# A change to a kernel

A Trainium2 kernel in raw Bass for eight cores. Each change is traced through the code before it is run; then its result is given, and at the end why.

## The inputs

The reference program's inputs, by name, type and shape, before any split over the cores:

~~~text
x: float32 [1, 1024, 128]
ctx_1024: float32 [1, 6404, 128]
g_xattn: float32 [2]
g_ffn: float32 [2]
L0_xattn_Wq: float32 [128, 128]
L0_xattn_Wk: float32 [128, 128]
L0_xattn_Wv: float32 [128, 128]
L0_xattn_gru_wih: float32 [384, 128]
L0_xattn_gru_whh: float32 [384, 128]
L0_xattn_gru_bih: float32 [384]
L0_xattn_gru_bhh: float32 [384]
L0_xattn_slot_norm_w: float32 [128]
L0_xattn_input_norm_w: float32 [128]
L0_ffn_centroids: float32 [64, 128]
L0_ffn_expert_biases: float32 [64]
L0_ffn_Ws_up: float32 [128, 64]
L0_ffn_Ws_down: float32 [64, 128]
L0_ffn_W_up: float32 [64, 128, 64]
L0_ffn_W_down: float32 [64, 64, 128]
L1_xattn_Wq: float32 [128, 1024]
L1_xattn_Wkv: float32 [128, 2048]
L1_xattn_Wo: float32 [1024, 128]
L1_xattn_ln_g: float32 [128]
L1_xattn_ln_b: float32 [128]
L1_ffn_w_router: float32 [128, 8]
L1_ffn_w_gating: float32 [128, 8]
L1_ffn_w_gate: float32 [8, 128, 512]
L1_ffn_w_up: float32 [8, 128, 512]
L1_ffn_w_down: float32 [8, 512, 128]
~~~

## The kernel

This version passes the check below. Parts that the changes do not touch are left out, as marked.

~~~python
import math
import concourse.bass as bass
from concourse import mybir
from contextlib import ExitStack
FP32 = mybir.dt.float32
BF16 = mybir.dt.bfloat16
FP16 = mybir.dt.float16
ALU = mybir.AluOpType
ACT = mybir.ActivationFunctionType
AX = mybir.AxisListType
NCORES = 8
P = 128
D = 128
# ... lines 14 to 16 left out
M = 6404
FULL = M // P
TAIL = M - FULL * P
UT = -(-M // P)
GT = 4
G = -(-UT // GT)
HEADS, DH = 16, 64
# ... lines 24 to 26 left out
HEAD_SCALE = DH ** -0.5
LIFT = 12 * math.log(2.0)
VAL_SCALE = float(2 ** 20)
# ... lines 30 to 35 left out
assert TO == P and T == INNER and CPE == GT
C_WIN, C_WSLOT, C_BIR, C_BIZ, C_BIN, C_BHR, C_BHZ, C_BHN, C_LNG, C_LNB = range(10)
# ... lines 38 to 46 left out
class Chain:
    def __init__(self, eng, sem, base=0):
        self.eng, self.sem, self.n = eng, sem, base
    def __call__(self, ins):
        self.n = self.n + 1
        ins.then_inc(self.sem, 1)
        self.eng.wait_ge(self.sem, self.n)
# ... lines 54 to 60 left out
def build(nc, a, out):
    with ExitStack() as stack:
        k = Core(nc, stack)
        k.x = k.sb("x_rows", [P, TT, D])
        k.cols = k.sb("cols_sb", [P, 10])
# ... lines 66 to 70 left out
        k.qk_scale = k.sb("q_gain_scale", [P, 1])
# ... lines 72 to 76 left out
        k.bsum = k.sb("gru_bias_sum", [P, 2])
        k.zbias_neg = k.sb("gru_z_bias_less", [P, 1])
        k.win_s = k.sb("win_scaled", [P, 1])
        k.o_bias = k.sb("ln_bias_less_gain", [P, 1])
# ... lines 81 to 87 left out
        k.norm_sems = [k.sem(f"own_norm_{n}") for n in ("root", "row", "turned", "ready", "dve")]
        k.ps = stack.enter_context(nc.psum_tensor("ps", [P, 8, 512], FP32))
        k.ld_x, k.ld_small, k.ld_slot_w, k.ld_w0 = (k.sem(f"ld_{n}") for n in ("x", "small", "slot_w", "w0"))
        with ExitStack() as l0:
            k.slots = k.sb("slots_t", [P, T], FP32, l0)
            k.rows = k.sb("ctx_rows", [P, UT, D + 1], FP32, l0)
            k.slot_w = k.sb("slot_w", [P, 9 * D], FP32, l0)
            k.lnr = k.sb("ctx_ln_r", [P, UT], FP32, l0)
            k.lnm = k.sb("ctx_ln_m", [P, UT], FP32, l0)
# ... lines 97 to 112 left out
class Joins:
# ... lines 114 to 155 left out
    def act_copy(self, act, n, odd):
# ... lines 157 to 159 left out
        scale = self.k.cols[:, C_LNG:C_LNG + 1] if self.ROUNDS[n][0] == "vo" else 1.0
# ... lines 161 to 167 left out
    def dve_copy(self, dve, n, odd):
# ... lines 169 to 171 left out
        scale = self.k.cols[:, C_LNG:C_LNG + 1] if self.ROUNDS[n][0] == "vo" else 1.0
        dve.tensor_scalar(into, product, scale, None, ALU.mult).then_inc(self.copied[n], 1)
CHUNKS = [(0, 8), (8, 20), (20, 36), (36, UT)]
R = 4
class SlotQueries:
    def __init__(self, k, scope):
# ... lines 178 to 183 left out
        self.slots_ready, self.sq_pool, self.sq_act, self.q_ps, self.ss, self.log, self.root, self.scaled, self.high, self.low = (
            k.sem(f"sq_{n}") for n in ("slots", "sq_pool", "sq_act", "q_ps", "ss", "log", "root", "scaled", "high", "low"))
    def products(self, pe, it, h, q_bank):
        pe.wait_ge(self.slots_ready, 2 * it + h + 1)
# ... lines 188 to 191 left out
    def square_first(self, pool, it):
        s = self.k.slots[:, half(0)]
        pool.wait_ge(self.slots_ready, 2 * it + 1)
        pool.tensor_tensor(self.t[0][:, half(0)], s, s, ALU.mult).then_inc(self.sq_pool, 1)
    def square_last(self, act, it):
        act.wait_ge(self.slots_ready, 2 * it + 2)
        act.activation(self.t[0][:, half(1)], self.k.slots[:, half(1)], ACT.Square).then_inc(self.sq_act, 1)
    def roots(self, act, it, ss_banks):
        for h in range(2):
# ... lines 201 to 203 left out
            act.activation(self.t[2][:, half(h)], self.t[1][:, half(h)], ACT.Exp, scale=-0.5).then_inc(self.root, 1)
    def scale(self, dve, it, h, q_bank):
        n = 2 * it + h - 1
        dve.wait_ge(self.root, n)
        dve.wait_ge(self.q_ps, n)
        dve.scalar_tensor_tensor(out=self.t[3][:, half(h)], in0=self.k.ps[:, q_bank, :], scalar=self.k.win_s[:, :],
                                 in1=self.t[2][:, half(h)], op0=ALU.mult, op1=ALU.mult).then_inc(self.scaled, 1)
    def highs(self, act, it):
        for h in range(2):
            act.wait_ge(self.scaled, 2 * it + h - 1)
            act.activation(self.qh[:, half(h)], self.t[3][:, half(h)], ACT.Copy).then_inc(self.high, 1)
    def lows(self, dve, it):
        for h in range(2):
            dve.wait_ge(self.high, 2 * it + h - 1)
# ... lines 218 to 228 stand in the diff
    POOL_ROWS = (1, 3, 6, 8, 9, 10, 11)
    def __init__(self, k, scope, q):
        self.k, self.q = k, q
        self.wqv_t = k.sb("slot_wqv_t", [P, 2 * D], FP32, scope)
        self.x_st, self.x_mv = k.sb("n0_stats", [P, TT, 6], FP32, scope), k.sb("n0_mv", [P, TT, 2], FP32, scope)
        self.x_lg, self.x_sc = (k.sb(f"n0_{n}", [P, 2, TT], FP32, scope) for n in ("log", "scale"))
        self.x_ms = k.sb("n0_mean_squares", [P, TT], FP32, scope)
        self.x_rs = k.sb("n0_rms_scale", [P, 3, TT], FP32, scope)
        self.st, self.mv = k.sb("ctx_stats", [P, UT, 6], FP32, scope), k.sb("ctx_mv", [P, UT, 2], FP32, scope)
        self.msq, self.lg, self.recips = (k.sb(f"ctx_{n}", [P, 2, UT], FP32, scope) for n in ("msq", "logs", "root_recips"))
        self.root, self.rms_v = (k.sb(f"ctx_{n}", [P, UT], FP32, scope) for n in ("root", "rms_v"))
        self.mask = k.sb("row_mask", [P, 1], FP32, scope)
        free = k.n_rows[:, :, :, :].rearrange("p t a d -> p (t a d)").bitcast(FP32)
        self.xn = free[:, 4 * INNER:5 * INNER].rearrange("p (c d) -> p c d", d=D)
        self.xr = free[:, 5 * INNER:5 * INNER + TT * D].rearrange("p (i d) -> p i d", d=D)
# ... lines 244 to 253 stand in the diff
            k.sem(f"c_{n}") for n in ("stats", "aggr", "mask", "msq", "roots", "scaled", "ln_scaled", "rows_act", "rows_pool", "turned", "pth", "ptl"))
    SMALL = ("cols", "gates", "cent_t", "bias_e", "rout_w")
    def chunk_of(self, j):
        return [lo <= j < hi for lo, hi in CHUNKS].index(True)
    def tiles_of(self, g):
        return range(GT * g, min(GT * g + GT, UT))
    def bank_of(self, g):
# ... lines 261 to 268 stand in the diff
        sp.dma_start(k.x[:, :, :], a["x"].rearrange("(i p) d -> p i d", p=P)).then_inc(k.ld_x, 16)
        body = a["ctx"][0, 0:FULL * P, :].rearrange("(p j) d -> p j d", j=FULL)
        for c, (lo, hi) in enumerate(CHUNKS):
            hi = min(hi, FULL)
            sp.dma_start(k.rows[:, lo:hi, 0:D], body[:, lo:hi, :]).then_inc(k.ld_ctx[c], 16)
            if c == 0:
                sp.dma_start(k.slot_w[:, :], a["slot_w"]).then_inc(k.ld_slot_w, 16)
                for dst, name in zip((k.cols, k.gates, k.cent, k.bias_e, k.rout), self.SMALL):
# ... lines 277 to 283 stand in the diff
        pool.tensor_copy(k.ident_h[:, :], k.ident[:, :]).then_inc(self.ident_ready, 1)
        chain(pool.memset(self.mask[:, :], 1.0))
        pool.affine_select(out=self.mask[:, :], in_=self.mask[:, :], compare_op=ALU.is_ge,
                           fill=0.0, base=TAIL - P, pattern=[[0, 1]], channel_multiplier=1).then_inc(self.mask_ready, 1)
        pool.wait_ge(self.xr_scaled, 1)
        for i in range(1, TT, 2):
            pool.tensor_scalar(self.xr[:, i, :], k.x[:, i, :], self.x_rs[:, 1, i:i + 1], self.x_rs[:, 2, i:i + 1],
                               ALU.mult, ALU.add).then_inc(self.xr_pool, 1)
        for c in range(2):
            pool.wait_ge(self.scaled, c + 1)
            for j in self.POOL_ROWS:
                if self.chunk_of(j) == c:
                    pool.tensor_scalar(k.rows[:, j, 0:D], k.rows[:, j, 0:D], self.rms_v[:, j:j + 1], 1.0,
                                       ALU.mult, ALU.mult).then_inc(self.rows_pool, 1)
            if c == 0:
# ... lines 299 to 304 stand in the diff
        dve.memset(k.mean_w[:, :], 1.0 / D)
        dve.memset(k.zero_h[:, :], 0.0)
        dve.memset(k.eps5[:, :], 1e-5)
        dve.memset(k.eps6[:, :], SLOT_EPS).then_inc(self.consts, 1)
        dve.memset(k.wvo[:, :, D], 1.0 / D)
        dve.memset(k.rows[:, :, D], VAL_SCALE)
        dve.wait_ge(k.ld_x, 16)
# ... lines 312 to 321 left out
        dve.wait_ge(k.ld_ctx[0], 16)
        self.stats(dve, 0, 4)
        dve.wait_ge(self.x_scaled, 1)
        dve.wait_ge(self.x_root, 2)
        dve.tensor_tensor(self.x_rs[:, 1, :], self.x_sc[:, 0, :], self.x_rs[:, 0, :], ALU.mult)
        dve.tensor_tensor(self.x_rs[:, 2, :], self.x_sc[:, 1, :], self.x_rs[:, 0, :], ALU.mult).then_inc(self.xr_scaled, 1)
        self.stats(dve, 4, 8)
# ... lines 329 to 335 stand in the diff
        dve.tensor_scalar(q.t[0][:, half(1)], k.ps[:, self.XR_BANK + 1, :], 1.0, None, ALU.mult).then_inc(self.xr_last, 1)
        self.stats(dve, 10, 20)
        self.squares(dve, 1)
        dve.wait_ge(self.win_ready, 1)
        for h in range(2):
            dve.wait_ge(self.q_high, h + 1)
# ... lines 342 to 348 stand in the diff
        for j in range(lo, hi):
            dve.wait_ge(self.stats_done, j + 1)
            dve.bn_aggr(self.mv[:, j, :], self.st[:, j, :]).then_inc(self.aggr_done, 1)
    def squares(self, dve, c):
        lo, hi = CHUNKS[c]
        msq, mv = self.msq, self.mv
        dve.wait_ge(self.aggr_done, hi)
        self.chain(dve.tensor_tensor(msq[:, 0, lo:hi], mv[:, lo:hi, 0], mv[:, lo:hi, 0], ALU.mult))
# ... lines 357 to 412 stand in the diff
        pe.wait_ge(self.consts, 1)
        keep_awake(k, pe, self.Q_BANK, 24)
        pe.wait_ge(self.ident_ready, 1)
        for h in range(2):
            pe.wait_ge(self.xr_act, 2 * h + 2)
            pe.wait_ge(self.xr_pool, 2 * h + 2)
            for i in range(4 * h, 4 * h + 4):
# ... lines 420 to 436 left out
    def turn(self, pe, g):
        ts = self.tiles_of(g)
# ... lines 439 to 441 left out
        for s, j in enumerate(ts):
            ins = pe.transpose(self.k.ps[:, self.bank_of(g), tile(s)], self.k.rows[:, j, 0:D], self.k.ident[:, :])
        ins.then_inc(self.turned, 1)
    def tensor_step(self, pe, j):
        if j in self.TURNS:
            self.turn(pe, self.TURNS[j])
        elif j in self.SLOTS:
            h = self.SLOTS[j]
# ... lines 450 to 453 left out
    def bank_free(self, pe, j):
        pe.wait_ge(self.low_done, 2 + sum(step < j for step in self.TURNS))
        halves_before = sum(step < j for step in self.SLOTS)
        if halves_before:
            pe.wait_ge(self.q.slots_ready, halves_before)
    def scalar(self, act):
        k, q, ps = self.k, self.q, self.k.ps
        self.act_chain = chain = Chain(act, self.a_ch)
# ... lines 462 to 478 left out
        act.wait_ge(k.ld_small, 16 * len(self.SMALL))
        act.activation(k.wqk[:, :], ps[:, self.W_BANK, 0:D], ACT.Copy, scale=k.cols[:, C_WSLOT:C_WSLOT + 1]).then_inc(self.w_copied, 1)
        self.roots(act, 0)
        act.wait_ge(self.scaled, 1)
        self.scaled_rows(act, [j for j in range(8) if j not in self.POOL_ROWS])
# ... lines 484 to 491 left out
        act.activation(k.wvi[:, :], ps[:, self.W_BANK, 0:3 * D], ACT.Copy, scale=k.cols[:, C_WIN:C_WIN + 1]).then_inc(self.w_copied, 1)
    def roots(self, act, c):
        lo, hi = CHUNKS[c]
        act.wait_ge(self.msq_ready, c + 1)
        self.act_chain(act.activation(self.lg[:, :, lo:hi], self.msq[:, :, lo:hi], ACT.Ln))
        act.activation(self.recips[:, :, lo:hi], self.lg[:, :, lo:hi], ACT.Exp, scale=-0.5)
        act.activation(self.root[:, lo:hi], self.lg[:, 0, lo:hi], ACT.Exp, scale=0.5).then_inc(self.roots_done, 1)
    def scaled_rows(self, act, js):
        for j in js:
            act.activation(self.k.rows[:, j, 0:D], self.k.rows[:, j, 0:D], ACT.Copy, scale=self.rms_v[:, j:j + 1]).then_inc(self.rows_act, 1)
    def high(self, act, g):
        ts = self.tiles_of(g)
# ... lines 504 to 509 stand in the diff
        if j - 2 in self.SLOTS:
            h = self.SLOTS[j - 2]
            act.wait_ge(self.xn_turned, h + 1)
# ... lines 513 to 522 stand in the diff
    whh = [k.slot_w[:, D * (6 + n):D * (7 + n)] for n in range(3)]
    qh, ql, e, el, t, slots_ready = sq.qh, sq.ql, sq.e, sq.el, sq.t, sq.slots_ready
    LEAD = 3
    LAST_CUT = 608
    def cut(j):
        return 0 if j < UT - 2 else LAST_CUT
    mx, nb, sums, rec = (k.sb(f"slot_{n}", [P, R, 1], FP32, scope) for n in ("mx", "nb", "sums", "rec"))
    vh, vl = (k.sb(n, [P, R, D + 1], FP16, scope) for n in ("slot_vh", "slot_vl"))
# ... lines 531 to 539 left out
    u_dve, u_act, ut_ps, ut_sb, r_ps, z_ps, n_ps, r_ready, z_ready, zh_ready, rh_ready, n_ready, g_dve, own_turned = (
        k.sem(f"sg_{n}") for n in ("u_dve", "u_act", "ut_ps", "ut_sb", "r_ps", "z_ps", "n_ps", "r", "z", "zh", "rh", "n", "dve", "own_turned"))
    joins, opening = Joins(k, scope), Opening(k, scope, sq)
    ACC = 4
    acc = [ps[:, ACC + i // 3, (D + 1) * (i % 3):(D + 1) * (i % 3) + D + 1] for i in range(TT)]
    AWAKE_OWN = 6
    AWAKE, AWAKE_GATES = 9, 10
    OWN_CUT = UT - 3
# ... lines 548 to 555 stand in the diff
                {3 + 6 * n: LN_COUNT[0] + LN_COUNT[1] + n for n in range(LN_COUNT[2])})
    def own_only(it):
        return it == LAST
    def tiles(it):
        return range(1 if own_only(it) else TT)
    def halves(it):
        return [slice(0, TO)] if own_only(it) else [half(0), half(1)]
    def gates_before(it):
# ... lines 564 to 575 left out
    def ln_row(it, j):
        return LN_ROWS[it].get(j)
    def ln_turn(it, j):
        return LN_TURNS[it].get(j)
    def ln_bank(it):
        return 5 if own_only(it) else 7
    with nc.Block() as block:
        @block.sync
        def _(sp):
            opening.load(sp, a)
# ... lines 586 to 592 left out
        def _(pe):
            opening.tensor(pe)
            for it in range(NITER):
                n0, own = it * UT, own_only(it)
                if it:
                    sq.products(pe, it, 0, 2)
                    for h in range(2):
                        sq.mean_squares(pe, it, h, h)
                    sq.products(pe, it, 1, 3)
                def scores(j):
# ... lines 603 to 605 left out
                    if not it and j % GT == 0:
                        pe.wait_ge(opening.low_done, j // GT + 1)
                    if j == 0 and it:
                        for h in range(2):
                            pe.wait_ge(sq.high, 2 * it + h - 1)
# ... lines 611 to 613 left out
                        for h in range(2):
                            pe.wait_ge(sq.low, 2 * it + h + 1)
# ... lines 616 to 618 left out
                    for h in range(2):
                        if j == 0:
                            pe.wait_ge(sq.low, h + 1)
# ... lines 622 to 668 left out
                        pe.matmul(ps[:, ACC + n, :], k.zero_h[:, 0:P], k.zero_h[:, :], start=True, stop=False, skip_group_check=True)
                if it:
                    zero_sums()
                width = halves(it)[0].stop
                def gate(bank, n, h, of_slots, first, stop):
                    lhs, rhs = (whh[n], slots) if of_slots else (wvi[:, n * D:n * D + D], t[4])
                    return pe.matmul(ps[:, bank + h, 0:width], lhs, rhs[:, halves(it)[h]], start=first, stop=stop)
                def early_gates(j):
# ... lines 677 to 682 stand in the diff
                    scores(j)
                if not it:
                    pe.wait_ge(opening.xr_copied, 1)
                    pe.wait_ge(opening.xr_last, 1)
                    pe.wait_ge(opening.w_copied, 2)
                    zero_sums()
                if own:
                    for j in range(UT + 1):
# ... lines 691 to 698 left out
                        turn_ln(ln_turn(it, j))
# ... lines 700 to 713 left out
                else:
                    for j in range(UT):
# ... lines 716 to 722 left out
                        if not it and (j in opening.TURNS or j in opening.SLOTS or ln_turn(it, j) is not None):
                            opening.bank_free(pe, j)
                            if sum(step < j for step in LN_STEPS[0]):
                                pe.wait_ge(nt_done, sum(step < j for step in LN_STEPS[0]))
                            opening.tensor_step(pe, j)
                        turn_ln(ln_turn(it, j))
# ... lines 729 to 753 left out
            pe.wait_ge(slots_ready, 2 * NITER + 1)
            pe.transpose(ps[:, 0, 0:P], slots[:, 0:TO], k.ident[:, :]).then_inc(own_turned, 1)
        @block.scalar
        def _(act):
            opening.scalar(act)
            for it in range(NITER):
                n0, own = it * UT, own_only(it)
                if it:
                    act.preload_act_table_set("natural_log_exp_and_others")
                    sq.square_last(act, it)
                    sq.roots(act, it, (0, 1))
                    sq.highs(act, it)
                def turned_ln(n):
                    if n is None:
                        return
                    act.wait_ge(nt_ps, n + 1)
                    act.activation(k.n_t[:, n, :, :], ps[:, ln_bank(it), 0:2 * P].rearrange("p (a n) -> p a n", a=2),
                                   ACT.Copy).then_inc(nt_done, 1)
                def ln_high(n):
                    if n is not None:
                        act.wait_ge(opening.ln_scaled, opening.chunk_of(n) + 1)
                        act.activation(k.n_rows[:, n, 0, :], k.rows[:, n, 0:D], ACT.Identity, bias=k.lnm[:, n:n + 1],
                                       scale=k.lnr[:, n:n + 1]).then_inc(nh_ready, 1)
# ... lines 777 to 783 left out
                def rows_high(j):
                    act.wait_ge(rec_ready, n0 + j + 1)
                    act.activation(vh[:, j % R, :], k.rows[:, j, :], ACT.Copy, scale=rec[:, j % R, :]).then_inc(vh_ready, 1)
                if own:
                    for j in range(UT + 1):
                        if j < UT:
                            exps(j)
                        if j >= 1:
                            rows_high(j - 1)
                        turned_ln(ln_turn(it, j - 3))
                    for odd in range(2):
                        joins.act_copy(act, 0, odd)
# ... lines 796 to 801 stand in the diff
                        ln_high(ln_row(it, j))
                act.preload_act_table(ACT.Sigmoid)
                if it == 0:
                    act.activation(k.tg[:, :], k.gates[:, :], ACT.Tanh)
                r, z, hn_r, n_t, u_t, z_not = t
                g0, width = gates_before(it), halves(it)[0].stop
                last = len(halves(it)) - 1
                def new(h, at):
                    act.wait_ge(rh_ready, g0 + h + 1)
                    act.activation(ps[:, GR + h, 0:width], hn_r[:, at], ACT.Tanh, bias=k.cols[:, C_BIN:C_BIN + 1]).then_inc(n_ready, 1)
# ... lines 812 to 821 left out
                for h, at in enumerate(halves(it)):
                    act.wait_ge(r_ps, g0 + h + 1)
                    act.activation(r[:, at], ps[:, GR + h, 0:width], ACT.Sigmoid, bias=k.bsum[:, 0:1]).then_inc(r_ready, 1)
# ... lines 825 to 827 left out
                    act.activation(z[:, at], ps[:, GZ + h, 0:width], ACT.Sigmoid, bias=k.bsum[:, 1:2]).then_inc(z_ready, 1)
                    if h:
                        act.activation(z_not[:, at], ps[:, GZ + h, 0:width], ACT.Sigmoid, bias=k.zbias_neg[:, :], scale=-1.0).then_inc(zn_act, 1)
# ... lines 831 to 837 left out
        def _(pool):
            opening.gpsimd(pool)
            for it in range(NITER):
                n0, own = it * UT, own_only(it)
                def ln_low(n):
# ... lines 843 to 846 left out
                    pool.wait_ge(opening.ln_scaled, opening.chunk_of(n) + 1)
                    pool.tensor_scalar(n32[:, :], k.rows[:, n, 0:D], k.lnr[:, n:n + 1], k.lnm[:, n:n + 1],
                                       ALU.mult, ALU.add).then_inc(n32_ready, 1)
                    pool.wait_ge(n32_ready, n + 1)
                    pool.wait_ge(nh_ready, n + 1)
                    pool.tensor_tensor(k.n_rows[:, n, 1, :], n32[:, :], k.n_rows[:, n, 0, :], ALU.subtract).then_inc(nl_ready, 1)
                for j in range(UT):
                    q = j % R
                    if own:
                        if j >= R:
                            pool.wait_ge(pv_done, n0 + j - R + 1)
                        if j % 2 == 0:
                            pool.wait_ge(exp_done, n0 + j + 1)
                            pool.tensor_tensor(el[:, q, 0:TO], e[:, q, 0:TO], top(e[:, q, 0:TO]), ALU.subtract).then_inc(el_pool, 1)
# ... lines 861 to 865 left out
                        pool.tensor_scalar(v32[:, :], k.rows[:, j, :], rec[:, q, :], None, ALU.mult).then_inc(v32_ready, 1)
                        pool.wait_ge(v32_ready, j + 1)
                        pool.wait_ge(vh_ready, n0 + j + 1)
                        pool.tensor_tensor(vl[:, q, :], v32[:, :], vh[:, q, :], ALU.subtract).then_inc(vl_ready, 1)
                        continue
                    pool.wait_ge(exp_done, n0 + j + 1)
                    if j >= R:
# ... lines 873 to 878 stand in the diff
                    if h == 0:
                        pool.tensor_scalar(t[5][:, at], t[1][:, at], -1.0, 1.0, ALU.mult, ALU.add).then_inc(zn_pool, 1)
                    pool.tensor_tensor(t[3][:, at], t[1][:, at], slots[:, at], ALU.mult).then_inc(zh_ready, 1)
                if not own:
                    sq.square_first(pool, it + 1)
        @block.vector
        def _(dve):
            m_chain, g_chain = Chain(dve, m_dve), Chain(dve, g_dve)
            opening.vector(dve)
            for it in range(NITER):
                n0, own = it * UT, own_only(it)
                if own:
                    dve.tensor_scalar(joins.bias[:, :], k.o_bias[:, :].to_broadcast([P, D]), 1.0, None, ALU.mult).then_inc(joins.bias_ready, 1)
                if it:
                    for h in range(2):
                        sq.scale(dve, it, h, 2 + h)
                    sq.lows(dve, it)
                def shift(j):
# ... lines 897 to 901 left out
                    dve.tensor_scalar(nb[:, q, :], mx[:, q, :], -1.0, LIFT, ALU.mult, ALU.add).then_inc(nb_ready, 1)
                def scaled(j):
                    q = j % R
                    dve.wait_ge(exp_done, n0 + j + 1)
                    if j >= R:
                        dve.wait_ge(pv_done, n0 + j - R + 1)
                    dve.reciprocal(rec[:, q, :], sums[:, q, :]).then_inc(rec_ready, 1)
                    if own:
                        if j % 2:
                            dve.tensor_tensor(el[:, q, 0:TO], e[:, q, 0:TO], top(e[:, q, 0:TO]), ALU.subtract).then_inc(el_dve, 1)
                        return
# ... lines 913 to 918 stand in the diff
                                             in1=vh[:, q, :], op0=ALU.mult, op1=ALU.subtract).then_inc(vl_ready, 1)
                def turned_ln(n):
                    if n is None:
                        return
                    dve.wait_ge(nt_ps, n + 1)
                    dve.tensor_scalar(k.n_t[:, n, :, :], ps[:, ln_bank(it), 0:2 * P].rearrange("p (a n) -> p a n", a=2),
                                      1.0, None, ALU.mult).then_inc(nt_done, 1)
                def own_rows_low(j):
# ... lines 927 to 929 left out
                    dve.scalar_tensor_tensor(out=vl[:, q, :], in0=k.rows[:, j, :], scalar=rec[:, q, :],
                                             in1=vh[:, q, :], op0=ALU.mult, op1=ALU.subtract).then_inc(vl_last, 1)
                ahead = 2 if own else 1
                for j in range(ahead):
                    shift(j)
                for j in range(UT):
                    if own:
                        scaled(j)
# ... lines 938 to 949 stand in the diff
                    own_rows_low(UT - 1)
                r, z, hn_r, zh, u_t, z_not = t
                n_t = zh
                g0, width = gates_before(it), halves(it)[0].stop
                def denominators(n):
                    if own:
                        dve.wait_ge(pv_done, n0 + UT)
# ... lines 957 to 961 left out
                    g_chain(dve.tensor_scalar(den[:, 0, of], sums_n, SLOT_EPS * VAL_SCALE, None, ALU.add))
# ... lines 963 to 985 left out
                def new_slots(h):
# ... lines 987 to 989 left out
                    dve.tensor_tensor(slots[:, at], ps[:, GR + h, 0:width], zh[:, at], ALU.add).then_inc(slots_ready, 1)
                for h, at in enumerate(halves(it)):
# ... lines 992 to 994 left out
                    g_chain(dve.scalar_tensor_tensor(out=hn_r[:, at], in0=ps[:, GH + h, 0:width],
                                                     scalar=k.cols[:, C_BHN:C_BHN + 1], in1=r[:, at],
                                                     op0=ALU.add, op1=ALU.mult))
# ... lines 998 to 1000 left out
                    dve.tensor_tensor(hn_r[:, at], ps[:, GN + h, 0:width], hn_r[:, at], ALU.add).then_inc(rh_ready, 1)
# ... lines 1002 to 1006 left out
            dve.scalar_tensor_tensor(out=k.x[:, 0, :], in0=ps[:, 0, 0:P], scalar=k.tg[:, 0:1], in1=k.x[:, 0, :],
                                     op0=ALU.mult, op1=ALU.add)
class OwnNorm:
    CHAINED = 4
    def __init__(self, k, scope, use):
# ... lines 1012 to 1014 left out
        self.mv = k.sb(f"n{use}_mv", [P, 2], FP32, scope)
        self.sc = k.sb(f"n{use}_sc", [P, 2], FP32, scope)
        self.root = k.sb(f"n{use}_root", [P, 1], FP32, scope)
        self.root_ready, self.row_ready, self.turned, self.ready, self.d_ch = k.norm_sems
    def vector(self, dve):
        chain, k, mv, sc = Chain(dve, self.d_ch, self.CHAINED * (self.use - 1)), self.k, self.mv, self.sc
        chain(dve.bn_stats(self.st[:, :], k.x[:, 0, :]))
        chain(dve.bn_aggr(mv[:, :], self.st[:, :]))
        dve.wait_ge(self.root_ready, self.use)
        chain(dve.reciprocal(sc[:, 0:1], self.root[:, :]))
        chain(dve.scalar_tensor_tensor(out=sc[:, 1:2], in0=mv[:, 0:1], scalar=-1.0, in1=sc[:, 0:1], op0=ALU.mult, op1=ALU.mult))
        dve.tensor_scalar(self.xn[:, :], k.x[:, 0, :], sc[:, 0:1], sc[:, 1:2], ALU.mult, ALU.add).then_inc(self.row_ready, 1)
# ... lines 1027 to 1031 left out
    def scalar(self, act, bank, after=ACT.Exp):
        act.wait_ge(self.d_ch, self.CHAINED * (self.use - 1) + 2)
        act.activation(self.root[:, :], self.mv[:, 1:2], ACT.Sqrt, bias=self.k.eps5[:, :]).then_inc(self.root_ready, 1)
# ... lines 1035 to 1037 left out
class FirstExperts:
    UP, TURN, Y = 0, 4, 6
    AHEAD = 4
    def __init__(self, k, scope):
        self.k = k
        self.groups = [range(c, min(c + GT, CH0)) for c in range(0, CH0, GT)]
# ... lines 1044 to 1047 left out
    def cols(self, g):
        return slice(0, len(self.groups[g]) * P)
    def up(self, pe, g):
# ... lines 1051 to 1055 left out
        out = self.k.ps[:, self.UP + g % self.AHEAD, self.cols(g)].rearrange("p (c n) -> p c n", n=P)
# ... lines 1057 to 1081 left out
    def scalar(self, act):
        ps, n = self.k.ps, len(self.groups)
        def inner(g):
# ... lines 1085 to 1087 left out
            act.activation(self.inner[:, g % 2, self.cols(g)], ps[:, self.UP + g % self.AHEAD, self.cols(g)], ACT.Silu).then_inc(self.in_ready, 1)
        def turned(g):
# ... lines 1090 to 1092 left out
            act.activation(self.ht[:, g % 2, self.cols(g)], ps[:, self.TURN + g % 2, self.cols(g)], ACT.Copy).then_inc(self.ht_ready, 1)
# ... lines 1094 to 1098 left out
    def vector(self, dve):
        for g, cs in enumerate(self.groups):
# ... lines 1101 to 1104 left out
            h, inner = (m[:, g % 2, self.cols(g)].rearrange("p (e f) -> p e f", f=F0) for m in (self.h, self.inner))
# ... lines 1106 to 1108 left out
def first_ffn(k, scope, a):
# ... lines 1110 to 1115 left out
    aff_ready, e_ready, zero, d_ch = (k.sem(f"top_{n}") for n in ("aff", "exp", "zero", "dve"))
    NORM_BANK, AFF_BANK = 6, 7
    aff = ps[:, AFF_BANK, 0:E0]
    with nc.Block() as block:
# ... lines 1120 to 1133 left out
        def _(act):
            norm.scalar(act, NORM_BANK, ACT.Silu)
            act.wait_ge(d_ch, 1)
# ... lines 1137 to 1140 left out
        def _(dve):
            norm.vector(dve)
            chain = Chain(dve, d_ch)
            dve.wait_ge(aff_ready, 1)
            chain(dve.tensor_tensor(biased[:, :], aff, k.bias_e[:, :], ALU.add))
# ... lines 1146 to 1149 left out
            chain(dve.scalar_tensor_tensor(out=x.cw[:, 0:E0], in0=sig[:, :], scalar=1.0, in1=rest[:, :], op0=ALU.add, op1=ALU.mult))
            chain(dve.tensor_reduce(total[:, 0:1], x.cw[:, 0:E0], AX.X, ALU.add))
            dve.wait_ge(zero, 1)
            chain(dve.tensor_scalar(x.cw[:, E0:E0 + 1], total[:, 0:1], 2e-8, None, ALU.add))
# ... lines 1154 to 1156 left out
            dve.scalar_tensor_tensor(out=k.x[:, 0, :], in0=ps[:, x.Y, 0:D], scalar=total[:, 1:2], in1=k.x[:, 0, :],
                                     op0=ALU.mult, op1=ALU.add)
class SecondExperts:
# ... lines 1160 to 1196 left out
    def vector(self, dve):
# ... lines 1198 to 1204 left out
        def summed(e):
# ... lines 1206 to 1210 left out
            return dve.scalar_tensor_tensor(out=k.x[:, 0, :], in0=k.ps[:, self.Y + e % 2, 0:D], scalar=self.cw[:, e:e + 1],
                                            in1=k.x[:, 0, :], op0=ALU.mult, op1=ALU.add).then_inc(self.summed, 1)
# ... lines 1213 to 1217 left out
def second_ffn(k, scope, out):
# ... lines 1219 to 1226 left out
    lg_ready, x_ready, e_ready, d_ch, out_done = (k.sem(f"soft_{n}") for n in ("lg", "x", "exp", "dve", "out"))
    NORM_BANK, LOGIT_BANK = 6, 7
    lg = ps[:, LOGIT_BANK, 0:2 * E1].rearrange("p (g e) -> p g e", g=2)
    with nc.Block() as block:
# ... lines 1231 to 1246 left out
        def _(dve):
            norm.vector(dve)
            chain = Chain(dve, d_ch)
            dve.wait_ge(lg_ready, 1)
            chain(dve.tensor_reduce(mx[:, :], lg, AX.X, ALU.max))
            dve.tensor_tensor(logit[:, :, :], lg, mx[:, :].unsqueeze(2).to_broadcast([P, 2, E1]),
                              ALU.subtract).then_inc(x_ready, 1)
            dve.wait_ge(e_ready, 1)
            chain(dve.tensor_reduce(total[:, 0, :], prob[:, :, :], AX.X, ALU.add))
# ... lines 1256 to 1259 left out
            chain(dve.tensor_reduce(cs[:, 0:1], prod[:, :], AX.X, ALU.add))
            chain(dve.tensor_scalar(cs[:, 0:1], cs[:, 0:1], 1e-9, None, ALU.add))
# ... lines 1262 to 1270 left out
def cross_attention(k, scope):
# ... lines 1272 to 1277 left out
    runmax = k.sb("run_max", [P, HEADS, G], FP32, scope)
# ... lines 1279 to 1304 left out
    MAXIMA = [[(h, g) for h in hs for g in range(G)] for hs in HEAD_GROUPS]
# ... lines 1306 to 1324 left out
    side_ready, side_free, kz_ready, qh_ready, ql_ready, o_copied, o_done, y_ch, d_ch = (
        k.sem(f"x_{n}") for n in ("side_ready", "side_free", "kz", "qh", "ql", "o_copied", "o_done", "y", "dve"))
    NORM_BANK, Q_BANK = 7, 0
    with nc.Block() as block:
        @block.tensor
        def _(pe):
# ... lines 1331 to 1338 left out
            def side(use):
# ... lines 1340 to 1343 left out
                if kind == "max":
                    h, g = MAXIMA[n][m]
                    q = q0h[:, tile(h)]
                    lo, hi = g * GT, min(g * GT + GT, FULL)
                    ins = pe.matmul(o[:, 0:(hi - lo) * P].rearrange("p (t n) -> p t n", n=P), q, k.n_t[:, lo:hi, 0, :],
                                    start=True, stop=True)
                    if g == G - 1:
                        at = (hi - lo) * P
                        ins = pe.matmul(o[:, at:at + TAIL], q, k.n_t[:, FULL, 0, P - TAIL:P], start=True, stop=True)
# ... lines 1353 to 1408 left out
        def _(act):
            norm.scalar(act, NORM_BANK)
            for n in range(NG):
                act.wait_ge(qk_ps, n + 1)
                for dst, done in ((q0h, q0h_done), (q0, q0_done)):
                    act.activation(dst[:, cols_of(n)], ps[:, Q_BANK + n, 0:width(n)], ACT.Copy, scale=k.qk_scale[:, :]).then_inc(done, 1)
# ... lines 1415 to 1437 left out
        def _(pool):
            for u in range(STEPS):
                if not is_dve(u):
# ... lines 1441 to 1444 left out
                    pool.tensor_tensor(el[:, q, 0:w], e[:, q, 0:w], top(e[:, q, 0:w]), ALU.subtract).then_inc(pool_low, 1)
        @block.vector
        def _(dve):
            chain, y_chain = Chain(dve, d_ch), Chain(dve, y_ch)
            norm.vector(dve)
            def low_exps(u):
                if u < STEPS and is_dve(u):
# ... lines 1452 to 1455 left out
                    dve.tensor_tensor(el[:, q, 0:w], e[:, q, 0:w], top(e[:, q, 0:w]), ALU.subtract).then_inc(dve_low, 1)
            def side(use):
# ... lines 1458 to 1460 left out
                if kind == "max":
                    h, g = MAXIMA[n][m]
                    keys = (FULL - g * GT) * P + TAIL if g == G - 1 else GT * P
                    dve.tensor_reduce(runmax[:, h, g:g + 1], ps[:, bank(use), 0:keys], AX.X, ALU.max).then_inc(side_free, 1)
                elif kind == "shift":
                    dve.wait_ge(q0_done, n + 1)
                    dve.tensor_tensor(q2[:, 0:w], q0[:, cols_of(n)], ps[:, bank(use), 0:w], ALU.subtract).then_inc(side_free, 1)
                else:
# ... lines 1469 to 1471 left out
                    for i, h in enumerate(hs):
                        y_chain(dve.scalar_tensor_tensor(out=k.o_const[:, :], in0=o[:, i, 0:D], scalar=o_rec[:, h:h + 1],
                                                         in1=k.o_const[:, :], op0=ALU.mult, op1=ALU.add))
                    dve.sem_inc(side_free, 1)
            def spread(n):
# ... lines 1477 to 1479 left out
                dve.tensor_scalar(kz[:, hs, :], cmax[:, hs].unsqueeze(2).to_broadcast([P, len(HEAD_GROUPS[n]), D]),
                                  -LIFT, 1.0 / D, ALU.add, ALU.mult).then_inc(kz_ready, 1)
            def low(n):
                dve.wait_ge(qh_ready, n + 1)
                w = width(n)
                dve.tensor_tensor(ql[:, n % 2, 0:w], q2[:, 0:w], qh[:, n % 2, 0:w], ALU.subtract).then_inc(ql_ready, 1)
# ... lines 1486 to 1502 left out
            dve.scalar_tensor_tensor(out=k.x[:, 0, :], in0=k.o_const[:, :], scalar=k.tg[:, 2:3], in1=k.x[:, 0, :],
                                     op0=ALU.mult, op1=ALU.add)
def kernel(**inputs):
# ... lines 1506 to 1514 left out
    arrays = {
        "ctx": np.ascontiguousarray(a["ctx_1024"]),
        "cols": np.ascontiguousarray(np.stack(
# ... lines 1518 to 1549 left out
~~~

## The check

Each version is built for the chip and then run in the instruction-level simulator with its race detector on. The run must end, and the outputs must be finite and agree with the reference within bounds. A version can fail by a data race, a semaphore race, a deadlock, NaN or inf, wrong values, a read of memory that it has not written, or a refusal by the build. The simulator fills memory that was never written with NaN and refuses most reads of bytes that still belong to an earlier tile.

## Change 1, to the kernel above

~~~diff
--- before.py
+++ after.py
@@ -218,11 +218,11 @@
             dve.tensor_tensor(self.ql[:, half(h)], self.t[3][:, half(h)], self.qh[:, half(h)], ALU.subtract).then_inc(self.low, 1)
 class Opening:
     HEAD = {0: 2, 1: 7}
-    TURNS = {0: 2, 4: 3, 8: 4, **{13 + 4 * n: 5 + n for n in range(G - 5)}}
-    SLOTS = {3: 0, 7: 1}
-    STATS = {**{n: (20 + 2 * n, 22 + 2 * n) for n in range(8)}, **{12 + n: (36 + 2 * n, min(38 + 2 * n, UT)) for n in range(8)}}
-    SQUARES, ROOTS, SCALES = {7: 2, 19: 3}, {8: 2, 20: 3}, {9: 2, 21: 3}
-    LN_SCALES = {1: 0, 5: 1, 10: 2, 22: 3}
+    TURNS = {0: 2, 5: 3, **{9 + 4 * n: 4 + n for n in range(G - 4)}}
+    SLOTS = {3: 0, 44: 1}
+    STATS = {**{n: (20 + 3 * n, min(23 + 3 * n, 36)) for n in range(6)}, **{6 + n: (36 + n, 37 + n) for n in range(UT - 36)}}
+    SQUARES, ROOTS, SCALES = {5: 2, 20: 3}, {6: 2, 21: 3}, {7: 2, 22: 3}
+    LN_SCALES = {1: 0, 3: 1, 9: 2, 24: 3}
     SMALL_STEP = 2
     BANK = 7
     XR_BANK, W_BANK, Q_BANK = 4, 6, 0
@@ -244,10 +244,10 @@
         k.ld_ctx = [k.sem(f"ld_ctx{c}") for c in range(len(CHUNKS))]
         (self.consts, self.ident_ready, self.x_stats, self.x_aggr, self.x_root, self.x_scaled, self.xn_ready, self.xn_turned, self.ms_ready,
          self.xr_scaled, self.xr_act, self.xr_pool, self.xr_turned, self.xr_copied, self.xr_last, self.q_ps, self.q_high, self.win_ready,
-         self.d_ch, self.a_ch, self.p_ch) = (
+         self.small_ready, self.d_ch, self.a_ch, self.p_ch) = (
             k.sem(n) for n in ("consts", "ident", "x_stats", "x_aggr", "x_root", "x_scaled", "xn_ready", "xn_turned", "ms_ready",
                                "xr_scaled", "xr_act", "xr_pool", "xr_turned", "xr_copied", "xr_last", "pro_q_ps", "pro_q_high", "win_ready",
-                               "pro_dve", "pro_act", "pro_pool"))
+                               "small", "pro_dve", "pro_act", "pro_pool"))
         self.w_turned, self.wt_ready, self.w_ps, self.w_copied = (k.sem(f"sw_{n}") for n in ("turned", "wt", "ps", "copied"))
         (self.stats_done, self.aggr_done, self.mask_ready, self.msq_ready, self.roots_done, self.scaled, self.ln_scaled, self.rows_act, self.rows_pool,
          self.turned, self.high_done, self.low_done) = (
@@ -261,8 +261,8 @@
         return self.HEAD.get(g, self.BANK)
     def rows_at(self, j):
         for step, g in self.TURNS.items():
-            if g >= 3 and j in (step - 3, step - 2):
-                return self.tiles_of(g)[2 * (j - step + 3):2 * (j - step + 3) + 2]
+            if g >= 3 and 0 <= j - step + GT < len(self.tiles_of(g)):
+                return self.tiles_of(g)[j - step + GT:j - step + GT + 1]
         return ()
     def load(self, sp, a):
         k = self.k
@@ -277,7 +277,8 @@
                     sp.dma_start(dst[:, :], a[name]).then_inc(k.ld_small, 16)
         sp.dma_start(k.rows[:, FULL, 0:D], a["ctx"][0, M - P:M, :]).then_inc(k.ld_ctx[-1], 16)
     def gpsimd(self, pool):
-        k, chain = self.k, Chain(pool, self.p_ch)
+        k = self.k
+        self.pool_chain = chain = Chain(pool, self.p_ch)
         chain(pool.memset(k.ident[:, :], 0.0))
         chain(pool.affine_select(out=k.ident[:, :], in_=k.ident[:, :], compare_op=ALU.not_equal, fill=1.0,
                                  base=0, pattern=[[-1, P]], channel_multiplier=1))
@@ -299,6 +300,24 @@
                 for i in range(TT):
                     pool.tensor_scalar(self.xn[:, i, :], k.x[:, i, :], self.x_sc[:, 0, i:i + 1], self.x_sc[:, 1, i:i + 1],
                                        ALU.mult, ALU.add).then_inc(self.xn_ready, 1)
+    def gpsimd_step(self, pool, j):
+        if j in self.SQUARES:
+            self.squares_beside(pool, self.SQUARES[j])
+        if j in self.SCALES:
+            self.scales(pool, self.pool_chain, self.SCALES[j])
+        if j in self.LN_SCALES:
+            self.ln_scales(pool, self.LN_SCALES[j])
+        if j == self.SMALL_STEP:
+            pool.wait_ge(self.k.ld_small, 16 * len(self.SMALL))
+            self.small(pool)
+    def squares_beside(self, pool, c):
+        lo, hi = CHUNKS[c]
+        msq, mv = self.msq, self.mv
+        pool.wait_ge(self.aggr_done, hi)
+        pool.tensor_scalar(msq[:, 1, lo:hi], mv[:, lo:hi, 1], 1e-5, None, ALU.add)
+        self.pool_chain(pool.tensor_tensor(msq[:, 0, lo:hi], mv[:, lo:hi, 0], mv[:, lo:hi, 0], ALU.mult))
+        self.pool_chain(pool.tensor_tensor(msq[:, 0, lo:hi], msq[:, 0, lo:hi], mv[:, lo:hi, 1], ALU.add))
+        pool.tensor_scalar(msq[:, 0, lo:hi], msq[:, 0, lo:hi], 1e-6, None, ALU.add).then_inc(self.msq_ready, 1)
     def vector(self, dve):
         k, q, chain = self.k, self.q, Chain(dve, self.d_ch)
         self.chain = chain
@@ -329,7 +348,7 @@
         self.squares(dve, 0)
         dve.wait_ge(k.ld_small, 16 * len(self.SMALL))
         dve.tensor_scalar(k.win_s[:, :], k.cols[:, C_WIN:C_WIN + 1], SLOT_SCALE, None, ALU.mult).then_inc(self.win_ready, 1)
-        self.scales(dve, 0)
+        self.scales(dve, chain, 0)
         dve.wait_ge(k.ld_ctx[1], 16)
         self.stats(dve, 8, 10)
         dve.wait_ge(self.xr_turned, 2)
@@ -342,7 +361,7 @@
             dve.scalar_tensor_tensor(out=q.ql[:, half(h)], in0=k.ps[:, self.Q_BANK + h, :], scalar=k.win_s[:, :],
                                      in1=q.qh[:, half(h)], op0=ALU.mult, op1=ALU.subtract).then_inc(q.low, 1)
         self.low(dve, 0)
-        self.scales(dve, 1)
+        self.scales(dve, chain, 1)
     def stats(self, dve, lo, hi):
         for j in range(lo, hi):
             dve.bn_stats(self.st[:, j, :], self.k.rows[:, j, 0:D]).then_inc(self.stats_done, 1)
@@ -357,56 +376,51 @@
         dve.tensor_scalar(msq[:, 1, lo:hi], mv[:, lo:hi, 1], 1e-5, None, ALU.add)
         dve.scalar_tensor_tensor(out=msq[:, 0, lo:hi], in0=msq[:, 0, lo:hi], scalar=1e-6, in1=mv[:, lo:hi, 1],
                                  op0=ALU.add, op1=ALU.add).then_inc(self.msq_ready, 1)
-    def scales(self, dve, c):
+    def scales(self, eng, chain, c):
         lo, hi = CHUNKS[c]
-        dve.wait_ge(self.roots_done, c + 1)
+        eng.wait_ge(self.roots_done, c + 1)
         if hi == UT:
-            dve.wait_ge(self.mask_ready, 1)
-            self.chain(dve.tensor_tensor(self.recips[:, 0, FULL:UT], self.recips[:, 0, FULL:UT], self.mask[:, :], ALU.mult))
-        dve.tensor_scalar(self.rms_v[:, lo:hi], self.recips[:, 0, lo:hi], VAL_SCALE, None, ALU.mult).then_inc(self.scaled, 1)
-    def ln_scales(self, dve, c):
+            eng.wait_ge(self.mask_ready, 1)
+            chain(eng.tensor_tensor(self.recips[:, 0, FULL:UT], self.recips[:, 0, FULL:UT], self.mask[:, :], ALU.mult))
+        eng.tensor_scalar(self.rms_v[:, lo:hi], self.recips[:, 0, lo:hi], VAL_SCALE, None, ALU.mult).then_inc(self.scaled, 1)
+    def ln_scales(self, pool, c):
         k, (lo, hi) = self.k, CHUNKS[c]
-        dve.scalar_tensor_tensor(out=k.lnr[:, lo:hi], in0=self.recips[:, 1, lo:hi], scalar=1.0 / VAL_SCALE,
-                                 in1=self.root[:, lo:hi], op0=ALU.mult, op1=ALU.mult)
-        self.chain(dve.tensor_tensor(k.lnm[:, lo:hi], self.mv[:, lo:hi, 0], self.recips[:, 1, lo:hi], ALU.mult))
-        ins = dve.tensor_scalar(k.lnm[:, lo:hi], k.lnm[:, lo:hi], -1.0, 1.0, ALU.mult, ALU.add)
+        pool.wait_ge(self.roots_done, c + 1)
+        pool.tensor_scalar(k.lnr[:, lo:hi], self.recips[:, 1, lo:hi], 1.0 / VAL_SCALE, None, ALU.mult)
+        self.pool_chain(pool.tensor_tensor(k.lnm[:, lo:hi], self.mv[:, lo:hi, 0], self.recips[:, 1, lo:hi], ALU.mult))
+        ins = pool.tensor_tensor(k.lnr[:, lo:hi], k.lnr[:, lo:hi], self.root[:, lo:hi], ALU.mult)
         if hi == UT:
-            self.chain(ins)
-            for v in (k.lnr[:, FULL:UT], k.lnm[:, FULL:UT], k.rows[:, FULL, D:D + 1]):
-                ins = dve.tensor_tensor(v, v, self.mask[:, :], ALU.mult)
+            self.pool_chain(ins)
+            for v in (k.lnr[:, FULL:UT], k.rows[:, FULL, D:D + 1]):
+                pool.tensor_tensor(v, v, self.mask[:, :], ALU.mult)
+        ins = pool.tensor_scalar(k.lnm[:, lo:hi], k.lnm[:, lo:hi], -1.0, 1.0, ALU.mult, ALU.add)
+        if hi == UT:
+            self.pool_chain(ins)
+            ins = pool.tensor_tensor(k.lnm[:, FULL:UT], k.lnm[:, FULL:UT], self.mask[:, :], ALU.mult)
         ins.then_inc(self.ln_scaled, 1)
-    def small(self, dve):
+    def small(self, pool):
         k = self.k
-        self.chain(dve.tensor_tensor(k.bsum[:, :], k.cols[:, C_BIR:C_BIZ + 1], k.cols[:, C_BHR:C_BHZ + 1], ALU.add))
-        dve.tensor_scalar(k.qk_scale[:, :], k.cols[:, C_LNG:C_LNG + 1], HEAD_SCALE, None, ALU.mult)
-        self.chain(dve.tensor_tensor(k.o_bias[:, :], k.cols[:, C_LNB:C_LNB + 1], k.cols[:, C_LNG:C_LNG + 1], ALU.subtract))
-        dve.tensor_scalar(k.zbias_neg[:, :], k.bsum[:, 1:2], -1.0, None, ALU.mult)
+        pool.tensor_scalar(k.qk_scale[:, :], k.cols[:, C_LNG:C_LNG + 1], HEAD_SCALE, None, ALU.mult)
+        self.pool_chain(pool.tensor_tensor(k.bsum[:, :], k.cols[:, C_BIR:C_BIZ + 1], k.cols[:, C_BHR:C_BHZ + 1], ALU.add))
+        pool.tensor_tensor(k.o_bias[:, :], k.cols[:, C_LNB:C_LNB + 1], k.cols[:, C_LNG:C_LNG + 1], ALU.subtract)
+        pool.tensor_scalar(k.zbias_neg[:, :], k.bsum[:, 1:2], -1.0, None, ALU.mult).then_inc(self.small_ready, 1)
     def low(self, dve, g):
         ts = self.tiles_of(g)
         at = slice(P * ts[0], P * (ts[-1] + 1))
         dve.wait_ge(self.high_done, g + 1)
         dve.scalar_tensor_tensor(out=self.k.ptl[:, at], in0=self.k.ps[:, self.bank_of(g), 0:len(ts) * P], scalar=1.0 / VAL_SCALE,
                                  in1=self.k.pth[:, at], op0=ALU.mult, op1=ALU.subtract).then_inc(self.low_done, 1)
-    def vector_shifted(self, dve, j):
+    def vector_gap(self, dve, j):
         if j == 0:
             self.low(dve, 1)
         elif j - 3 in self.TURNS:
             self.low(dve, self.TURNS[j - 3])
-    def vector_step(self, dve, j):
         if j in self.STATS:
             lo, hi = self.STATS[j]
             c = self.chunk_of(lo)
             if lo == CHUNKS[c][0]:
                 dve.wait_ge(self.k.ld_ctx[c], 16 * (1 + (c == len(CHUNKS) - 1)))
             self.stats(dve, lo, hi)
-        if j in self.SQUARES:
-            self.squares(dve, self.SQUARES[j])
-        if j in self.SCALES:
-            self.scales(dve, self.SCALES[j])
-        if j in self.LN_SCALES:
-            self.ln_scales(dve, self.LN_SCALES[j])
-        if j == self.SMALL_STEP:
-            self.small(dve)
     def tensor(self, pe):
         k, q, ps = self.k, self.q, self.k.ps
         w = k.slot_w
@@ -504,6 +518,11 @@
         act.wait_ge(self.turned, g + 1)
         act.activation(self.k.pth[:, P * ts[0]:P * (ts[-1] + 1)], self.k.ps[:, self.bank_of(g), 0:len(ts) * P], ACT.Copy,
                        scale=1.0 / VAL_SCALE).then_inc(self.high_done, 1)
+    def scalar_gap(self, act, j):
+        js = self.rows_at(j)
+        if js:
+            act.wait_ge(self.scaled, self.chunk_of(js[0]) + 1)
+            self.scaled_rows(act, js)
     def scalar_step(self, act, j):
         if j - 2 in self.TURNS:
             self.high(act, self.TURNS[j - 2])
@@ -513,10 +532,9 @@
             act.activation(self.k.slots[:, half(h)], self.k.ps[:, self.BANK, :], ACT.Copy).then_inc(self.q.slots_ready, 1)
         if j in self.ROOTS:
             self.roots(act, self.ROOTS[j])
-        js = self.rows_at(j)
-        if js:
-            act.wait_ge(self.scaled, self.chunk_of(js[0]) + 1)
-            self.scaled_rows(act, js)
+        if j == max(self.LN_SCALES) + 1:
+            act.wait_ge(self.ln_scaled, len(CHUNKS))
+            act.wait_ge(self.small_ready, 1)
 def slot_attention(k, scope, sq, a):
     nc, ps, slots = k.nc, k.ps, k.slots
     wvi = k.wvi
@@ -548,8 +566,8 @@
     GR, GZ, GN, GH = 0, 2, 4, 6
     GATES_BESIDE = {UT - 2: (GZ, 1), UT - 1: (GR, 0)}
     LAST = NITER - 1
-    LN_EARLY = 10
-    LN_ROWS = ({32 + 2 * n - 2: n for n in range(LN_EARLY)}, {UT * n // (UT - LN_EARLY): LN_EARLY + n for n in range(UT - LN_EARLY)}, {})
+    LN_EARLY = 20
+    LN_ROWS = ({10 + 2 * n: n for n in range(LN_EARLY)}, {UT * n // (UT - LN_EARLY): LN_EARLY + n for n in range(UT - LN_EARLY)}, {})
     LN_STEPS = ([], [s for s in range(5, 48)])
     LN_COUNT = (len(LN_STEPS[0]), len(LN_STEPS[1]), UT - len(LN_STEPS[0]) - len(LN_STEPS[1]))
     LN_TURNS = ({s: n for n, s in enumerate(LN_STEPS[0])}, {s: LN_COUNT[0] + n for n, s in enumerate(LN_STEPS[1])},
@@ -677,6 +695,8 @@
                     if j in GATES_BESIDE:
                         bank, n = GATES_BESIDE[j]
                         pe.wait_ge(exp_done, n0 + j + 1)
+                        if not it:
+                            pe.wait_ge(sq.slots_ready, 2)
                         for h in range(len(halves(it))):
                             gate(bank, n, h, True, True, False)
                 for j in range(LEAD):
@@ -796,6 +816,8 @@
                 else:
                     for j in range(UT):
                         exps(j)
+                        if not it:
+                            opening.scalar_gap(act, j)
                         rows_high(j)
                         if not it:
                             opening.scalar_step(act, j)
@@ -873,6 +895,8 @@
                         pool.wait_ge(pv_done, n0 + j - R + 1)
                     at = slice(cut(j), T)
                     pool.tensor_tensor(el[:, q, at], e[:, q, at], top(e[:, q, at]), ALU.subtract).then_inc(el_ready, 1)
+                    if not it:
+                        opening.gpsimd_step(pool, j)
                     ln_low(ln_row(it, j))
                 for h, at in enumerate(halves(it)):
                     pool.wait_ge(z_ready, gates_before(it) + h + 1)
@@ -913,6 +937,9 @@
                     if cut(j):
                         at = slice(0, cut(j))
                         dve.tensor_tensor(el[:, q, at], e[:, q, at], top(e[:, q, at]), ALU.subtract)
+                    if not it:
+                        opening.vector_gap(dve, j)
+                    turned_ln(ln_turn(it, j - 2))
                     dve.wait_ge(rec_ready, n0 + j + 1)
                     dve.wait_ge(vh_ready, n0 + j + 1)
                     dve.scalar_tensor_tensor(out=vl[:, q, :], in0=k.rows[:, j, :], scalar=rec[:, q, :],
@@ -938,12 +965,7 @@
                     if j + ahead < UT:
                         shift(j + ahead)
                     if not own:
-                        if not it:
-                            opening.vector_shifted(dve, j)
-                        turned_ln(ln_turn(it, j - 2))
                         scaled(j)
-                        if not it:
-                            opening.vector_step(dve, j)
                     elif j > OWN_CUT:
                         own_rows_low(j - 1)
                 if own:
~~~

### Trace

**Step 1, the hunks.**
- Schedule: `TURNS`, `SLOTS`, `STATS`, `SQUARES`, `ROOTS`, `SCALES` and `LN_SCALES` get new steps.
- Semaphores: `small_ready`, with name "small", is added.
- `rows_at`: one tile per step, four steps before each turn.
- `gpsimd`: the Chain is kept as `pool_chain`. `gpsimd_step` and `squares_beside` are new.
- `vector`: `scales` takes an engine and a chain.
- `ln_scales` and `small` move to Pool. `vector_gap` joins the low halves and the statistics.
- Act: `scalar_gap` stands before `rows_high`, with waits on `ln_scaled` and `small_ready` at one step.
- `LN_EARLY` goes 10 to 20, and rows start at step 10.
- PE: a wait for `slots_ready` 2 at the gates beside.
- DVE: the gap and `turned_ln` move inside `scaled`.

**Step 2, the numbers.** M = 6404 gives FULL = 50, TAIL = 4, UT = 51, G = 13. `TURNS` is 0:2, 5:3, 9:4, 13:5, and so on to 41:12, so groups 2 to 12 each appear once. `STATS` covers (20,23) to (35,36) at steps 0 to 5, then tiles 36 to 50 at steps 6 to 20, with no hole. The DMA wait keys on `lo == CHUNKS[c][0]`: lo = 20 at step 0 and lo = 36 at step 6, both present. The latter waits for 32, which covers body and tail row. The semaphore tuple gains one target and one string in the same place, so the unpacking matches.

**Step 3, row scaling.** Group 3 (step 5) gives steps 1 to 4, tiles 12 to 15. Group 4 gives steps 5 to 8, tiles 16 to 19. Group 12 at step 41 has three tiles, so steps 37 to 39 give 48 to 50. The windows are disjoint and the order ascends. The count waited for in `turn` is in left-out lines, but the order of `rows_act` increments is unchanged. Tile 12 needs `scaled` 2, from the DVE opening. Tile 20 at step 9 needs 3, from Pool step 7. Tile 36 at step 25 needs 4, from Pool step 22. Each is earlier than its use.

**Step 4, can the chunk 2 chain close on itself?** Act step 6 waits `msq_ready` 3, from Pool step 5. Pool waits `aggr_done` 36, from DVE gap 5. That gap needs `exp_done` 6, already issued by Act at `exps(5)`, and vh of tile 4. DVE also passed `shift(6)`, whose scores PE issues with LEAD 3 at about step 3. Nothing returns to Act step 6. Chunk 3 is alike: DVE gap 20, Pool 20, Act 21, Pool 22, Act gap 25. Act's wait for `ln_scaled` 4 at step 25 is met by Pool step 24, which needs only `exp_done` 25, roots 4, and earlier row halves. Its own `ln_low` of step 24 follows the increment.

**Step 5, are turned groups low before the scores?** Group g is turned at 4g − 7, high on Act at 4g − 5, low in DVE gap 4g − 4. Scores of tile 4g are asked for at PE step 4g − 3. For g = 4: 9, 11, 12, against 13. DVE gap 12 needs `exp_done` 13, whose scores come at PE step 9. For g = 12: 41, 43, 44, against 45. The start differs: PE's turn at step 0 waits `low_done` 2, and `low(dve, 1)` now stands inside `scaled(0)`, behind `exp_done` 1. Scores 0 to 2 are issued by `for j in range(LEAD)` before the step loop, so `exps(0)` can run and that wait opens.

**Step 6, bank 7 and the late slots half.** At step 5 `bank_free` waits `low_done` 3 (DVE gap 3) and `slots_ready` 1 (Act step 5). Act step 5 needs rec 5 and scores 5, from PE step 2. At step 44 PE waits `low_done` 2 + 11 = 13, the low of group 12 in DVE gap 44. That gap needs exps 44 and pv of tile 40, not pv 44. Act copies the half at step 46. PE reads `slots` at step 49 for GZ, and the added `pe.wait_ge(sq.slots_ready, 2)` orders that. Pool's `t[1]*slots` waits `z_ready`, incremented by Act after its copy. The DVE increment to 3 comes behind the gates, so no mixed increments.

**Step 7, does xn survive until step 44?** xn begins at fp32 4 × 1024. One n_rows tile holds 2 × 128 two-byte elements, 128 fp32, so xn is tiles 32 to 39. Iteration 0 now writes tiles 0 to 19 only, ending at fp32 2560. xr is tiles 40 to 47, also untouched. Iteration 1 writes tiles 20 to 50 after Act has waited `xn_turned`. Whether anything else borrows tiles 10 to 19 would stand in left-out lines; the printed ones show only xn and xr there.

**Step 8, layer norm rows.** Tile 0 at step 10 needs `ln_scaled` 1 (Pool step 1), tile 8 at step 26 needs 2 (Pool step 3). Rows 12 to 19 are scaled by Act by step 8; Pool reads tile 12 at step 34 behind `exp_done` 35. In iteration 1 tile 20 + m comes at 51m // 31: distinct steps, m = 30 at 49. Tile 42 is written at 36 and turned at 47. The total 20 + 31 = 51 holds.

**Step 9, Pool arithmetic and same-engine reads.** `squares_beside` chains the square and the sum before each reader. In `ln_scales`, lnr is written unchained, then the lnm product is chained, then lnr is read. Does lnm's semaphore cover lnr? Each Q7 core takes the next instruction after its share of the last, and completion needs all eight, as the Trainium skill's GPSIMD Engine Reference states; so it does. For chunk 3, lnr is chained before the mask, and lnm is chained after `* -1`-style scaling and before its mask. `small` chains bsum before `zbias_neg`. All operands are SBUF and the ops are tensor_scalar or tensor_tensor, so the PSUM ban on GpSimd is not touched. Values equal the old formulas up to rounding.

**Step 10, mixed increments and cross-engine readers.** `msq_ready` 1 and 2 come from DVE, 3 and 4 from Pool. Pool 3 is behind `aggr_done` 36, which DVE reaches after its second increment. `scaled` is ordered by the same path. The masked `rows[:, 50, D]` is read by Act at step 50, after `ln_scaled` 4, and by DVE after `vh_ready`. bsum and zbias_neg are read by Act after `small_ready`; o_bias by DVE in the last iteration, behind later Act increments.

**Step 11, the moved `turned_ln`.** In iteration 1 it waits for PE's turn of step j − 2, while `rec_ready` is already given. PE step j − 2 needs vl up to j − 2, done before `scaled(j)`. The own iteration returns from `scaled` earlier and keeps its own path.

**Step 12, weighing.** No fault follows from the printed lines. The riskiest access is PE's read of slots half 1 at step 49, closed by `pe.wait_ge(sq.slots_ready, 2)`; next are the earlier writes to n_rows tiles 10 to 19, resting partly on unseen allocations. The forecast is a pass.

Verdict before the run: it passes the check (chance of passing: 80 in 100).

### Result

The version passed the check. It also gave the right result on a Trainium2 chip.

## Why change 1 passed

A near version deadlocked:

~~~text
DeadlockException: Deadlock detected!
simulate(): machine quiescent with 28 timeline(s) still parked — deadlock:
  core 0 I-5043: parked on SemWait { wait: SyncWait { sync_type: semaphore, id: 201, ant_name: Some("c_msq"), wait_mode: sem_ge_imm, wait_value: Some(4), wait_reg: None }, receive_overhead_ns: 8 }
  core 0 I-6106: parked on SemWait { wait: SyncWait { sync_type: semaphore, id: 199, ant_name: Some("c_aggr"), wait_mode: sem_ge_imm, wait_value: Some(51), wait_reg: None }, receive_overhead_ns: 35 }
[cut]
~~~

From that version to this one:

~~~diff
--- before.py
+++ after.py
@@ -221,5 +221,5 @@
     TURNS = {0: 2, 5: 3, **{9 + 4 * n: 4 + n for n in range(G - 4)}}
     SLOTS = {3: 0, 44: 1}
-    STATS = {**{n: (20 + 3 * n, min(23 + 3 * n, 36)) for n in range(6)}, **{8 + n: (36 + n, 37 + n) for n in range(UT - 36)}}
+    STATS = {**{n: (20 + 3 * n, min(23 + 3 * n, 36)) for n in range(6)}, **{6 + n: (36 + n, 37 + n) for n in range(UT - 36)}}
     SQUARES, ROOTS, SCALES = {5: 2, 20: 3}, {6: 2, 21: 3}, {7: 2, 22: 3}
     LN_SCALES = {1: 0, 3: 1, 9: 2, 24: 3}
~~~

The easiest place to break is the chunk 3 handover, which crosses three in-order engines. At step 20 Pool's `squares_beside` waits for `aggr_done` 51, tile 50's statistics included. At step 21 Act's `roots` waits for `msq_ready` 4, which Pool gives only after that.

In the passing version, `**{6 + n: (36 + n, 37 + n) for n in range(UT - 36)}` puts tile 50 (n = 14) in DVE gap 20. That gap stands in `scaled(20)`, behind `exp_done` 21, and Act issues `exps(20)` before it parks at step 21.

With `8 + n` tile 50 falls in gap 22, behind `exp_done` 23. `exps(22)` comes after Act's step 21, so there is a ring: Act waits for Pool, Pool for DVE, DVE for Act. The message shows two members. I-5043 is parked on `c_msq` at 4, which in the printed code only Act's `roots` waits for, and I-6106 on `c_aggr` at 51, which is Pool's wait in `squares_beside`. DVE's park is not among the lines shown. Gap 21 is reachable, so `aggr_done` could get to 50.

The deciding rule comes from the code: the last statistics of a chunk must sit in a gap whose `exp_done` Act gives before it waits for that chunk's roots. The message shows two of the ring's three waits, and the third, DVE's wait for `exp_done` 23, follows from the code. A start of `7 + n` would also fit by this count (not run).

The trace in hindsight. The forecast was right. Step 4 decided it: "DVE gap 20, Pool 20, Act 21" is the chain the near version breaks, though it did not say how tight it is: by the count above, one gap later would still run, and two gaps later deadlocks. One claim there is false: Pool step 24 "needs only `exp_done` 25, roots 4, and earlier row halves". It also waits for `pv_done` 21, from tile 20's products. That wait closes no ring in the printed lines.

The other counts hold: low of group 12 in gap 44, `low_done` 13, xn on tiles 32 to 39, and tile 42 written at 36 and turned at 47.

Steps 3, 7 and 11 leaned on left-out lines: the wait in `turn`, other users of `n_rows`, and what PE needs per step. The pass found no fault there in the simulator, and the chip run gave the right result.

To carry over. When per-tile work is spread over steps of several in-order engines, compute the step of the last item of each chunk, and check that the engine feeding that step issues its increment before it waits for the chunk's result.
